# A change to a kernel

A Trainium2 kernel in raw Bass. Each change is traced through the code before it is run; then its result is given, and at the end why.

## The inputs

From the reference program:

~~~python
kernel_name = 'mk_prb_d1_jaxref_r8_db2e30'
~~~

The reference program's inputs, by name, type and shape:

~~~text
L0_attn_x: float32 [32, 256, 128]
L0_attn_ln1_g: float32 [128]
L0_attn_ln1_b: float32 [128]
L0_attn_ln2_g: float32 [128]
L0_attn_ln2_b: float32 [128]
L0_attn_rms_in_w: float32 [128]
L0_attn_Wq: float32 [128, 128]
L0_attn_Wk: float32 [128, 128]
L0_attn_Wv: float32 [128, 256]
L0_attn_conv_q_w: float32 [128, 4]
L0_attn_conv_k_w: float32 [128, 4]
L0_attn_conv_v_w: float32 [256, 4]
L0_attn_Wa: float32 [128, 4]
L0_attn_dt_bias: float32 [4]
L0_attn_A_log: float32 [4]
L0_attn_Wb: float32 [128, 4]
L0_attn_Wg: float32 [128, 256]
L0_attn_o_norm_w: float32 [64]
L0_attn_Wo: float32 [256, 128]
L0_attn_W2: float32 [128, 128]
L0_attn_b2: float32 [128]
L0_ffn_shared_up: float32 [2, 64, 128]
L0_ffn_shared_down: float32 [2, 128, 64]
L0_ffn_routed_up: float32 [16, 64, 128]
L0_ffn_routed_down: float32 [16, 128, 64]
L0_ffn_router_w: float32 [16, 128]
~~~

## The kernel

This version passes the check below. Parts that the changes do not touch are left out, as marked.

~~~python
from contextlib import ExitStack
import concourse.bass as bass
from concourse import mybir
F32 = mybir.dt.float32
BF16 = mybir.dt.bfloat16
ALU = mybir.AluOpType
ACT = mybir.ActivationFunctionType
AX = mybir.AxisListType
P = 128
T = 256
SEQ = 4
N = SEQ * T
TILES = N // P
HALF = 512
C = 32
NC_SEQ = T // C
NCH = N // C
H = 4
KD = 32
VD = 64
# ... lines 21 to 43 left out
def step_at(r, i, groups):
    s = NSTEPS * r + i - BEHIND
    return divmod(s, NSTEPS) if 0 <= s < groups * NSTEPS else None
def _jobs(groups):
# ... lines 48 to 50 left out
    def steps(r, places):
        mixed.extend(("up", *step_at(r, i, groups)) for i in places if step_at(r, i, groups))
# ... lines 53 to 58 left out
    for r in range(groups + 1):
# ... lines 60 to 68 left out
        if r == groups:
# ... lines 70 to 77 left out
        dense += [("pairs", r, q) for q in range(4)]
        dense += [("qkv", r, b, hf) for b in (2, 3) for hf in range(2)]
        if r + 1 < groups:
            features(r + 1)
        dense += [("mergeX", r)]
        if r + 1 < groups:
# ... lines 84 to 89 left out
def build(nc, x, consts, sel_in, wproj_in, wup_in, wdown_in, wo_in, w2_in, router_in, vecs_in, rowb_in,
          out, scr_a, scr_t):
    groups = x.shape[0] // N
    ctx = ExitStack()
    with ctx:
        def sb(name, shape, dt=F32):
            return ctx.enter_context(nc.sbuf_tensor(name, shape, dt))
        class Signal:
            def __init__(self, name, per, first=0):
                self.sem = ctx.enter_context(nc.semaphore(name))
                self.per, self.first = per, first
            def at(self, g, k):
                return g * self.per + (self.first + k)
# ... lines 103 to 135 left out
        fromst = sb("fromst", [P, NCH, C])
# ... lines 137 to 172 left out
        vtok = sb("vtok", [P, NCH, VD])
        egend = sb("egend", [P, NCH])
        state = sb("state", [P, SEQ, VD])
# ... lines 176 to 193 left out
        at, at_turned = am, brow[:, :, :]
# ... lines 195 to 214 left out
        dense, mixed = _jobs(groups)
# ... lines 216 to 233 left out
        rstd1_ready = Signal("rstd1_ready", 1)
        xn_ready = Signal("xn_ready", 1)
        xs_ready = Signal("xs_ready", 1)
        xx2_ready = Signal("residual_sum_ready", 1)
        xres_loaded = Signal("x_again_loaded", 16)
        hsq_ready = Signal("hsq_ready", 2)
        rms_ready = Signal("rms_ready", 1)
        hn_ready = Signal("hn_ready", 1)
        er_ready = Signal("router_exp_ready", 1)
        gate_ready = Signal("gate_ready", 1)
        gate_stored = Signal("gate_stored", 16)
        gate_loaded = [Signal(f"gates{n}_loaded", 32 * len(ROUTED) // DEPTH) for n in range(DEPTH)]
        hid_ready = Signal("hidden_gated", len(ROUTED))
        zexp_ready = Signal("zexp_ready", 2)
        gb_ready = Signal("decay_beta_ready", 1)
        conv_ready = Signal("conv_ready", 4)
        act_ready = Signal("act_ready", 4)
        sq_ready = Signal("qk_squares_ready", 2)
        rl2_ready = Signal("qk_scale_ready", 2)
        kq_ready = Signal("kq_ready", 2)
        mcum_ready = Signal("mcum_ready", 1)
        mask_ready = Signal("masked_decay_ready", 2)
        at_ready = Signal("at_ready", 4)
        at_stored = Signal("at_stored", 16)
        lane_ready = Signal("lanes_loaded", 64)
        inv_ready = Signal("inverse_ready", 1)
        inv_stored = Signal("inverse_stored", 16)
        tt_loaded = Signal("tt_loaded", 64)
        ttb_ready = Signal("ttb_ready", 1)
        at_turned_ready = Signal("at_turned_ready", 1)
        inv_turned_ready = Signal("inverse_turned_ready", 1)
# ... lines 265 to 270 stand in the diff
        ks_full = Signal("ks_full", NC_SEQ)
        r_ready = Signal("resid_ready", NC_SEQ)
        d_full = Signal("delta_full", NC_SEQ)
        d_ready = Signal("delta_ready", NC_SEQ)
        o_full = Signal("o_full", NC_SEQ)
        o_ready = Signal("o_ready", NC_SEQ)
        ds_full = Signal("state_sum_full", NC_SEQ)
        osq_ready = Signal("o_squares_ready", NC_SEQ)
        oms_ready = Signal("o_mean_ready", NC_SEQ)
        orr_ready = Signal("o_scale_ready", NC_SEQ)
        oT_ready = Signal("oT_ready", NC_SEQ)
        og_ready = Signal("og_ready", NC_SEQ)
        stats2 = Signal("stats2_ready", 1)
        rstd2_ready = Signal("rstd2_ready", 1)
        h2_ready = Signal("h2_ready", 1)
        def bank(g, name, *rest):
            return ps[:, bank_at[(name, g, *rest)][0], :]
        def room(g, name, *rest):
            job = (name, g, *rest)
            b, n = bank_at[job]
            assert ahead[b].pop(0) == job, job
            return free[b].sem, n + 1
        def filled(g, name, *rest):
            return full[bank_at[(name, g, *rest)][0]].sem
        def full_of(g, name, *rest):
            b, n = bank_at[(name, g, *rest)]
            return full[b].sem, n + 1
        def emptied(g, name, *rest):
            return free[bank_at[(name, g, *rest)][0]].sem
        def copied(g, name, *rest):
            b, n = bank_at[(name, g, *rest)]
# ... lines 302 to 317 left out
        def step(r, i):
            return step_at(r, i, groups)
        def hid_at(p, n):
            return (p * NSTEPS + n) % DEPTH
        last_p = groups - 1
        block = ctx.enter_context(nc.Block())
        @block.sync
        def _(sp):
# ... lines 326 to 362 left out
                    .then_inc(xres_loaded.sem, 16)
            def store_gate(g):
                sp.wait_ge(*copied(g, "gateT"))
                sp.dma_start(gate_scr[g % 2].rearrange("e t n -> (e t) n"), gateT[:]).then_inc(gate_stored.sem, 16)
            def load_gate(q, at_):
                hf, m = STEPS[ROUTED[at_]]
                if at_ == 0:
                    sp.wait_ge(gate_stored.sem, gate_stored.at(q, 16))
                before = q * len(ROUTED) + at_ - DEPTH
                if before >= 0:
                    sp.wait_ge(hid_ready.sem, before + 1)
                for e in range(2):
                    row = gate_scr[q % 2][2 * (m - 1) + e, 4 * hf:4 * hf + 4, :].rearrange("t n -> (t n)")
                    sp.dma_start(gates[e * (P // 2):(e + 1) * (P // 2), at_ % DEPTH, :],
                                 row.unsqueeze(0).broadcast_to([P // 2, HALF])) \
                        .then_inc(gate_loaded[at_ % DEPTH].sem, 16)
            def load_behind(r, i):
                if step(r, i) and step(r, i)[1] in ROUTED:
                    q, n = step(r, i)
                    q, at_ = divmod(q * len(ROUTED) + gated(n) - 1 + DEPTH, len(ROUTED))
                    if q < groups:
                        load_gate(q, at_)
            def round_(r):
                p, g = r - 1, r
                for i in range(NSTEPS):
                    if i == 1 and g + 1 < groups:
                        load_next(g)
                    if i == 3 and g < groups:
                        load_again(g)
                    if i == 4 and g < groups:
                        store_gate(g)
# ... lines 394 to 400 stand in the diff
                    if i == 13 and g < groups:
                        relayout_back(g)
                    load_behind(r, i)
            for r in range(groups + 1):
                round_(r)
            store(last_p)
            sp.wait_ge(y_stored.sem, 16 * groups + 1)
        @block.gpsimd
        def _(pool):
            def rsqrt_into(dst, src, tmp, eps, link):
                link(pool.tensor_tensor(tmp, src, k_(eps).broadcast_to(list(src.shape)), ALU.add))
                return pool.tensor_tensor(dst, tmp, k_(K_MHALF).broadcast_to(list(src.shape)), ALU.pow)
            def front(g, link):
                pool.wait_ge(stats1.sem, stats1.at(g, 1))
                pool.tensor_tensor(less[:, 0, :], mv[:, :, 0], k_(K_MONE).broadcast_to([P, TILES]), ALU.mult)
                link(rsqrt_into(rstd[:, :], mv[:, :, 1], lnw[:, 0, :], K_LNEPS, link))
                link(pool.tensor_tensor(lnw[:, 1, :], mv[:, :, 1], rstd[:, :], ALU.mult))
                link(pool.tensor_tensor(less[:, 1, :], less[:, 0, :], rstd[:, :], ALU.mult))
                link(pool.tensor_tensor(lnw[:, 2, :], lnw[:, 1, :], rstd[:, :], ALU.mult))
                rsqrt_into(rs2[:, :], lnw[:, 2, :], lnw[:, 3, :], K_LNEPS, link).then_inc(rstd1_ready.sem, 1)
            def masks(g):
                pool.wait_ge(conv_ready.sem, conv_ready.at(g, 2))
                pool.wait_ge(*copied(g, "decay", 1))
                pool.tensor_tensor(pmask, decay[:], bc_mid(cst[:, C_UPTO:C_UPTO + C], NCH), ALU.mult) \
                    .then_inc(mask_ready.sem, 1)
                pool.wait_ge(*copied(g, "brow", 1))
                pool.tensor_tensor(am, decay[:], brow[:], ALU.mult).then_inc(mask_ready.sem, 1)
            def out_norm(p, c, link):
                pool.wait_ge(oms_ready.sem, oms_ready.at(p, c + 1))
                rsqrt_into(orr[:, c::NC_SEQ], oms[:, c::NC_SEQ], omr[:, c::NC_SEQ], K_EPS, link) \
                    .then_inc(orr_ready.sem, 1)
            def out_gate(p, c):
                pool.wait_ge(oT_ready.sem, oT_ready.at(p, c + 1))
                for v2 in range(2):
                    ins = pool.tensor_tensor(bchunk(og, v2, c), bchunk(og, v2, c), bchunk(ogate, v2, c), ALU.mult)
# ... lines 436 to 447 left out
            def sums(p):
                if p + 2 < groups:
# ... lines 450 to 462 left out
            def round_(r):
                p, g, after = (q if 0 <= q < groups else None for q in (r - 1, r, r + 1))
                chain = [0]
                def link_b(ins):
# ... lines 467 to 469 left out
                for c in range(NC_SEQ):
                    if p is not None and c >= 1:
                        out_norm(p, c - 1, link_b)
# ... lines 473 to 481 left out
                if p is not None:
                    out_norm(p, NC_SEQ - 1, link_b)
# ... lines 484 to 490 left out
            for r in range(groups + 1):
                round_(r)
        @block.scalar
        def _(act):
# ... lines 495 to 543 left out
            def rms(g):
                act.preload_act_table_set("natural_log_exp_and_others")
# ... lines 546 to 549 left out
                    act.activation(half(rl[:, 0, :], hf), bank(g, "rms", hf), ACT.Ln, bias=k_(K_EPS)) \
                        .then_inc(emptied(g, "rms", hf), 1)
                act.wait_ge(*copied(g, "rms", 0))
                act.wait_ge(*copied(g, "rms", 1))
                act.activation(rl[:, 0, :], rl[:, 0, :], ACT.Exp, scale=-0.5).then_inc(rms_ready.sem, 1)
            def small_exps(g, link):
                act.preload_act_table_set("natural_log_exp_and_others")
                act.wait_ge(*copied(g, "router"))
                act.activation(er[:], lsh[:], ACT.Exp).then_inc(er_ready.sem, 1)
                act.wait_ge(*copied(g, "ab"))
                link(act.activation(zabs[:], zab[:], ACT.Abs))
                act.activation(zexp[:], zabs[:], ACT.Exp, scale=-1.0).then_inc(zexp_ready.sem, 1)
                act.wait_ge(zexp_ready.sem, zexp_ready.at(g, 1))
                act.activation(zln[:], zexp[:, :, 0:H], ACT.Ln, bias=k_(K_ONE)).then_inc(zexp_ready.sem, 1)
            def silu(g, b4):
                act.wait_ge(conv_ready.sem, conv_ready.at(g, b4 + 1))
                act.activation(conv[:, b4, :], conv[:, b4, :], ACT.Silu).then_inc(act_ready.sem, 1)
            def squares(g, b2):
                act.wait_ge(act_ready.sem, act_ready.at(g, b2 + 1))
                act.activation(sq[:, b2, :], conv[:, b2, :], ACT.Square).then_inc(sq_ready.sem, 1)
            def early(p, g, c):
                if c == 0 and g is not None:
                    project(g, 0)
                    if not g:
                        project(g, 1)
                if c == 1 and g:
                    project(g, 1)
                if c == 2:
                    if g is not None:
                        for hf in range(2):
                            act.wait_ge(*full_of(g, "brow", hf))
# ... lines 581 to 587 stand in the diff
                    take_gate(g)
                if c >= 6 and g is not None:
                    project(g, c - 4)
            def late(p, g, after, c, link):
                if c == 0:
                    if g is not None:
                        small_exps(g, link)
                    if p:
                        norm2(p - 1)
                if c in (1, 2) and g is not None:
                    silu(g, c - 1)
                    squares(g, c - 1)
                if c == 3 and g is not None:
                    exp_of(g, "fromstart", fromst)
                if c == 5 and after is not None:
                    normalise(after)
                if c == 6 and after is not None:
                    normalise_again(after)
            def take_gate(g):
                act.wait_ge(*full_of(g, "gateT"))
                if g:
                    act.wait_ge(gate_stored.sem, gate_stored.at(g - 1, 16))
                act.activation(gateT[:], bank(g, "gateT")[:, 0:P], ACT.Copy).then_inc(emptied(g, "gateT"), 1)
            def norms(g, b2):
                for hf in range(2):
                    act.wait_ge(*full_of(g, "l2", b2, hf))
                    act.activation(half(rl[:, b2, :], hf), bank(g, "l2", b2, hf), ACT.Ln,
                                   bias=k_(K_EPSQ if b2 == 0 else K_EPS)).then_inc(emptied(g, "l2", b2, hf), 1)
                act.wait_ge(*copied(g, "l2", b2, 0))
                act.wait_ge(*copied(g, "l2", b2, 1))
                act.activation(rl[:, b2, :], rl[:, b2, :], ACT.Exp, scale=-0.5).then_inc(rl2_ready.sem, 1)
            def keep_pt(p, g):
                act.wait_ge(*copied(g, "pairs", 3))
# ... lines 621 to 627 left out
            def gelu(r, i):
                if step(r, i):
                    p, n = step(r, i)
                    act.wait_ge(*full_of(p, "up", n))
# ... lines 632 to 634 left out
                    act.activation(hid[:, hid_at(p, n), :], bank(p, "up", n), ACT.Gelu).then_inc(emptied(p, "up", n), 1)
# ... lines 636 to 646 left out
            def o_copy(p, c):
                act.wait_ge(o_full.sem, o_full.at(p, c + 1))
                act.activation(bseq(o, c), by_seq(BANK_O), ACT.Copy).then_inc(o_ready.sem, 1)
            def o_squares(p, c):
                act.wait_ge(o_ready.sem, o_ready.at(p, c + 1))
                act.activation(bseq(on, c), bseq(o, c), ACT.Square, scale=VD ** -0.5).then_inc(osq_ready.sem, 1)
            def norm2(p):
                act.wait_ge(rstd2_ready.sem, rstd2_ready.at(p, 1))
                for t in range(TILES):
                    ins = act.activation(h2[:, t, :], x2[:, t, :], ACT.Identity, scale=rstd2[:, t:t + 1],
                                         bias=less2[:, 1, t:t + 1])
                ins.then_inc(h2_ready.sem, 1)
            def turned(p):
                act.wait_ge(xx2_ready.sem, xx2_ready.at(p, 1))
                act.wait_ge(*full_of(p, "h2T", 0))
                act.wait_ge(*full_of(p, "h2T", 1))
                for hf in range(2):
                    act.activation(half(h2T, hf), bank(p, "h2T", hf), ACT.Identity,
                                   scale=vecs[:, V_LN2G:V_LN2G + 1], bias=vecs[:, V_LN2B:V_LN2B + 1]) \
                        .then_inc(emptied(p, "h2T", hf), 1)
            def gelu2(p):
                for hf in range(2):
                    act.wait_ge(*full_of(p, "w2", hf))
                    act.activation(half(gelT, hf), bank(p, "w2", hf), ACT.Gelu, bias=vecs[:, V_B2:V_B2 + 1]) \
                        .then_inc(emptied(p, "w2", hf), 1)
            def round_(r):
                p, g, after = (q if 0 <= q < groups else None for q in (r - 1, r, r + 1))
                chain = [0]
                def link(ins):
                    chain[0] += 1
# ... lines 677 to 682 stand in the diff
                        gelu(r, 2 * c - 1)
                    if c != 3:
                        gelu(r, 2 * c)
                    early(p, g, c)
                    if p is not None:
                        o_copy(p, c)
                        o_squares(p, c)
                    if p and c == 1:
                        turned(p - 1)
                    if p and c == 2:
                        gelu2(p - 1)
                    if c == 2:
                        gelu(r, 5)
                    late(p, g, after, c, link)
                    if c == 3:
                        gelu(r, 6)
                gelu(r, 15)
                if after is not None:
                    features(after)
                gelu(r, 16)
                if after is not None:
                    feature_squares(after)
                gelu(r, 17)
                if g is not None:
                    merge(g)
                if after is not None:
                    rms(after)
                if g is not None:
                    silu(g, 2)
                    silu(g, 3)
# ... lines 713 to 724 left out
            for r in range(groups + 1):
                round_(r)
        @block.vector
        def _(dve):
# ... lines 729 to 733 left out
            def convolve(g, b4, link):
# ... lines 735 to 737 left out
                for i in range(PAD):
                    w = vecs[:, V_CONV + TAPS * b4 + i:V_CONV + TAPS * b4 + i + 1]
                    ins = dve.scalar_tensor_tensor(out=cv, in0=raw[b4][:, :, i:i + T], scalar=w, in1=cv,
# ... lines 741 to 784 left out
            def take_inverse(g, link):
                dve.wait_ge(*full_of(g, "mergeZ"))
                z = bank(g, "mergeZ").rearrange("p (c i) -> p c i", i=HB)
                ins = dve.tensor_tensor(ttb0[:, :, HB:C], ttb0[:, :, HB:C], z, ALU.subtract)
# ... lines 789 to 791 left out
            def early(p, g, after, c, link):
# ... lines 793 to 820 left out
                if c == 4:
                    pairs(g, (0, 1))
# ... lines 823 to 828 left out
            def late(p, g, c, link):
# ... lines 830 to 839 left out
                if c == 4:
                    pairs(g, (2, 3))
# ... lines 842 to 864 left out
            def scale(p, g):
# ... lines 866 to 870 left out
                dve.tensor_tensor(kg[:], chunks(conv[:, 1, :]), fromst[:], ALU.mult).then_inc(scaled_ready.sem, 1)
                dve.tensor_tensor(kend[:], kcol, bc_last(decay[:, :, C - 1], C), ALU.mult) \
                    .then_inc(scaled_ready.sem, 1)
                dve.tensor_tensor(qg[:], chunks(conv[:, 0, :]), fromst[:], ALU.mult).then_inc(scaled_ready.sem, 1)
            def scale_one(g, b2):
                dve.wait_ge(rl2_ready.sem, rl2_ready.at(g, b2 + 1))
                dve.tensor_tensor(conv[:, b2, :], conv[:, b2, :], rl[:, b2, :], ALU.mult) \
                    .then_inc(kq_ready.sem, 1)
            def keys_in_columns(g):
                dve.wait_ge(kq_ready.sem, kq_ready.at(g, 2))
                dve.transpose(kcol, chunks(conv[:, 1, :])).then_inc(kcol_ready.sem, 1)
            def pairs(g, quarters):
                dve.wait_ge(mask_ready.sem, mask_ready.at(g, 2))
                for q in quarters:
                    dve.wait_ge(*full_of(g, "pairs", q))
                    pr = bank(g, "pairs", q).rearrange("p (c n) -> p c n", n=2 * C)
                    eight = slice(8 * q, 8 * q + 8)
                    dve.tensor_tensor(at[:, eight, :], pr[:, :, C:2 * C], am[:, eight, :], ALU.mult) \
                        .then_inc(at_ready.sem, 1)
                    dve.tensor_tensor(pmask[:, eight, :], pr[:, :, 0:C], pmask[:, eight, :],
                                      ALU.mult).then_inc(emptied(g, "pairs", q), 1)
            def clear_lanes(p, link):
                if p:
                    dve.wait_ge(*full_of(p - 1, "w2", 1))
                link(dve.memset(lane_t, 0.0))
                link(dve.memset(raw_[:, LANE_T:LANE_T + N:C + 1], 1.0))
            def turn_pairs(g):
                dve.wait_ge(*copied(g, "brow", 1))
                dve.wait_ge(mask_ready.sem, mask_ready.at(g, 2))
                dve.transpose(bcol, brow[:]).then_inc(bcol_ready.sem, 1)
                dve.wait_ge(bcol_ready.sem, bcol_ready.at(g, 1))
                dve.wait_ge(at_ready.sem, at_ready.at(g, 4))
                dve.transpose(at_turned, at).then_inc(at_turned_ready.sem, 1)
            def to_columns(g):
                for v2 in range(2):
# ... lines 906 to 912 stand in the diff
                    at_ = gated(n) - 1
                    arrived = gate_loaded[at_ % DEPTH]
                    dve.wait_ge(arrived.sem, arrived.at(p, 32 * (at_ // DEPTH + 1)))
                    dve.wait_ge(*copied(p, "up", n))
                    h = hid[:, hid_at(p, n), :]
                    dve.tensor_tensor(h, h, gates[:, at_ % DEPTH, :], ALU.mult).then_inc(hid_ready.sem, 1)
            def add_ffn(p, hf):
                four = slice(4 * hf, 4 * hf + 4)
                dve.wait_ge(xres_loaded.sem, xres_loaded.at(p, 16))
                dve.wait_ge(down_done.sem, down_done.at(p, (hf + 1) * BLKS))
                xres = xres_[p % 3]
# ... lines 924 to 929 stand in the diff
                link(dve.tensor_tensor(sdec[:], state[:], bc_last(egend[:, c::NC_SEQ], VD), ALU.mult))
            def chunk_last(p, c):
                dve.wait_ge(ds_full.sem, ds_full.at(p, c + 1))
                dve.tensor_tensor(state[:], sdec[:], by_seq(*D), ALU.add).then_inc(s_ready.sem, 1)
            def out_mean(p, c):
                dve.wait_ge(osq_ready.sem, osq_ready.at(p, c + 1))
                dve.tensor_reduce(oms[:, c::NC_SEQ], bseq(on, c), AX.X, ALU.add).then_inc(oms_ready.sem, 1)
            def out_turn(p, c, link):
                dve.wait_ge(orr_ready.sem, orr_ready.at(p, c + 1))
                link(dve.tensor_tensor(bseq(on, c), bseq(o, c), bc_last(orr[:, c::NC_SEQ], VD), ALU.mult))
                for v2 in range(2):
                    ins = dve.transpose(bchunk(og, v2, c), bseq(on, c)[:, :, v2 * 32:v2 * 32 + 32])
                ins.then_inc(oT_ready.sem, 1)
            def residual(p):
                for hf in range(2):
                    four = slice(4 * hf, 4 * hf + 4)
                    dve.wait_ge(*full_of(p, "enc", hf))
                    dve.tensor_tensor(x2[:, four, :], tiles(bank(p, "enc", hf)), xn_[p % 3][:, four, :], ALU.add) \
                        .then_inc(emptied(p, "enc", hf), 1)
            def statistics2(p):
                for hf in range(2):
                    dve.wait_ge(*copied(p, "enc", hf))
                for t in range(TILES):
                    ins = dve.bn_stats(st2[:, t, :], x2[:, t, :])
                ins.then_inc(dve_p.sem, 1)
                dve.wait_ge(dve_p.sem, dve_p.at(p, 1))
                dve.memset(spare[:, 0:1], 0.0)
                for t in range(TILES):
                    last = dve.bn_aggr(mv2[:, t, :], st2[:, t, :])
                last.then_inc(stats2.sem, 1)
            def output(p):
                dve.wait_ge(xx2_ready.sem, xx2_ready.at(p, 1))
                for hf in range(2):
                    four = slice(4 * hf, 4 * hf + 4)
                    dve.wait_ge(*full_of(p, "final", hf))
                    xres = xres_[p % 3]
                    dve.tensor_tensor(xres[:, four, :], tiles(bank(p, "final", hf)), xres[:, four, :], ALU.add) \
                        .then_inc(emptied(p, "final", hf), 1)
            def inverse_step(j, link):
                left = HB - 1 - j
                m = lane_m[:, 0:2 * (j + 1) * left].rearrange("p (b l i) -> p b l i", b=2, i=left)
                row = diag_a[:, :, j:j + 1, j + 1:HB].broadcast_to([P, 2, j + 1, left])
                col = diag_t[:, :, 0:j + 1, j:j + 1].broadcast_to([P, 2, j + 1, left])
                link(dve.tensor_tensor(m, row, col, ALU.mult))
                return dve.tensor_tensor(diag_t[:, :, 0:j + 1, j + 1:HB], diag_t[:, :, 0:j + 1, j + 1:HB], m,
                                         ALU.subtract)
            def round_(r):
                p, g, after = (q if 0 <= q < groups else None for q in (r - 1, r, r + 1))
                chain = {"a": 0, "b": 0}
                def link_a(ins):
                    chain["a"] += 1
                    ins.then_inc(dve_a.sem, 1)
                    dve.wait_ge(dve_a.sem, dve_a.at(g, chain["a"]))
                def link_b(ins):
# ... lines 984 to 1006 stand in the diff
                        chunk_last(p, c)
                    if c != 3:
# ... lines 1009 to 1014 stand in the diff
                    out_turn(p, NC_SEQ - 2, link_b)
                    out_mean(p, NC_SEQ - 1)
                product(r, 15)
                if g is not None:
                    turn_inverse(g)
                    convolve(g, 3, link_a)
                if p is not None:
                    out_turn(p, NC_SEQ - 1, link_b)
# ... lines 1023 to 1033 stand in the diff
                    assert chain["b"] == dve_b.per, chain
                if after is not None:
                    new_hn(after)
                if g is None:
                    statistics2(p)
                    output(p)
            def weights():
                dve.wait_ge(loaded.sem, 144)
                dve.tensor_scalar(wproj[:], wproj_raw, vecs[:, V_RMS:V_RMS + 1], None, ALU.mult)
                dve.tensor_scalar(wo[:, 0, :], wo_raw[:, 0, :], vecs[:, V_ON0:V_ON0 + 1], None, ALU.mult)
                dve.tensor_scalar(wo[:, 1, :], wo_raw[:, 1, :], vecs[:, V_ON1:V_ON1 + 1], None, ALU.mult)
                dve.tensor_copy(ident_b[:], ident).then_inc(cst_ready.sem, 1)
                dve.wait_ge(cst_ready.sem, 3)
                dve.tensor_scalar(neg_a[:], exp_a[:], -1.0, None, ALU.mult).then_inc(cst_ready.sem, 1)
                dve.wait_ge(cst_ready.sem, 4)
            statistics(0)
            weights()
            new_hn(0)
            for r in range(groups + 1):
                round_(r)
        @block.tensor
        def _(pe):
            pe.wait_ge(loaded.sem, 144)
            pe.wait_ge(cst_ready.sem, 4)
            def one(g, job, lhs, rhs):
                pe.wait_ge(*room(g, *job))
                pe.matmul(bank(g, *job), lhs, rhs, start=True, stop=True).then_inc(filled(g, *job), 1)
            def turn(g, job, blocks):
                pe.wait_ge(*room(g, *job))
                for n, t in enumerate(blocks):
                    ins = pe.transpose(bank(g, *job)[:, n * P:(n + 1) * P], t, ident)
# ... lines 1065 to 1086 left out
            def slot(g, c):
                if c == 0:
                    pe.wait_ge(hn_ready.sem, hn_ready.at(g, 1))
                    project(g, 0)
                    if not g:
                        project(g, 1)
                    pe.wait_ge(*copied(g, "xnT", 0))
                    pe.wait_ge(*copied(g, "xnT", 1))
                    pe.wait_ge(*room(g, "router"))
                    for t in range(TILES):
                        ins = pe.matmul(bank(g, "router")[:, t * E:(t + 1) * E], xnT_[g % 2][:, t * P:(t + 1) * P], wrout[:],
                                        start=True, stop=True)
                    ins.then_inc(filled(g, "router"), 1)
                    pe.wait_ge(*room(g, "ab"))
                    for t in range(TILES):
                        ins = pe.matmul(bank(g, "ab")[:, t * 2 * H:(t + 1) * 2 * H], hn[:, t * P:(t + 1) * P],
                                        wproj[:, W_AB:W_AB + 2 * H], start=True, stop=True)
                    ins.then_inc(filled(g, "ab"), 1)
                if c == 1 and g:
                    project(g, 1)
                if c == 2:
                    pe.wait_ge(gb_ready.sem, gb_ready.at(g, 1))
                    for name, kind in (("grow", 0), ("brow", 1)):
                        for hf in range(2):
                            turn(g, (name, hf), [gb[:, kind, t].rearrange("p h r -> p (h r)")
                                                 for t in range(4 * hf, 4 * hf + 4)])
                if c == 3:
                    pe.wait_ge(mcum_ready.sem, mcum_ready.at(g, 1))
                    sums_of(g, "decay", C_LATER)
                    for b2 in range(2):
                        pe.wait_ge(sq_ready.sem, sq_ready.at(g, b2 + 1))
                        col = (C_HEADQ, C_HEAD)[b2]
                        for hf in range(2):
# ... lines 1120 to 1126 stand in the diff
                mc = mcum.rearrange("p c i -> p (c i)")
                for hf in range(2):
                    one(g, (name, hf), cst[:, col:col + P], half(mc, hf))
            def pairs(g, quarters):
                pe.wait_ge(kq_ready.sem, kq_ready.at(g, 2))
                for q in quarters:
                    pe.wait_ge(*room(g, "pairs", q))
                    hold()
                    for n in range(8):
                        cols = slice((8 * q + n) * C, (8 * q + n + 1) * C)
                        ins = heads(n, bank_at[("pairs", g, q)][0], 2 * C, lambda r: conv[r, 1, cols],
                                    lambda r: conv[r, 0:2, cols], True, True)
                    ins.then_inc(filled(g, "pairs", q), 1)
            def merge(g, part):
                if part == 0:
                    pe.wait_ge(at_turned_ready.sem, at_turned_ready.at(g, 1))
                    pe.wait_ge(inv_turned_ready.sem, inv_turned_ready.at(g, 1))
                    pe.wait_ge(*room(g, "mergeX"))
                    hold()
                for c in range(part * NCH // 4, (part + 1) * NCH // 4):
                    ins = heads(c, bank_at[("mergeX", g)][0], HB, lambda r: at_turned[r, c, :],
                                lambda r: ttb0[r, c, HB:C], True, True)
                if part == 3:
                    ins.then_inc(filled(g, "mergeX"), 1)
            def merge_last(g, part):
                if part == 0:
                    pe.wait_ge(*copied(g, "mergeX"))
                    pe.wait_ge(*room(g, "mergeZ"))
                    hold()
                for c in range(part * NCH // 4, (part + 1) * NCH // 4):
                    ins = heads(c, bank_at[("mergeZ", g)][0], HB,
# ... lines 1158 to 1166 left out
            def up(r, i):
                if step(r, i):
                    p, n = step(r, i)
                    hf, m = STEPS[n]
                    one(p, ("up", n), wup[:, m, :], half(xnT_[p % 2], hf))
            def down(r, i):
                if step(r, i):
                    p, n = step(r, i)
                    hf, m = STEPS[n]
                    if m == 0:
                        pe.wait_ge(*copied(p, "up", n))
# ... lines 1178 to 1187 left out
            def chunk_first(p, c):
                if c == 0:
                    if p:
                        pe.wait_ge(s_ready.sem, s_ready.at(p, 0))
                        pe.wait_ge(o_ready.sem, o_ready.at(p, 0))
                    pe.wait_ge(scaled_ready.sem, scaled_ready.at(p, 3))
                pe.wait_ge(s_ready.sem, s_ready.at(p, c + 1))
                if c == 0:
                    hold()
                for b in range(SEQ):
                    ins = heads(b, BANK_CHAIN, VD, lambda r: kg[r, b * NC_SEQ + c, :],
                                lambda r: state[r, b, :], True, True)
                ins.then_inc(ks_full.sem, 1)
                if c:
                    pe.wait_ge(o_ready.sem, o_ready.at(p, c))
                for b in range(SEQ):
                    heads(b, BANK_O, VD, lambda r: qg[r, b * NC_SEQ + c, :], lambda r: state[r, b, :],
                          b == 0, False)
# ... lines 1206 to 1221 left out
                                lambda r: delta[r, b, :], True, True, at_=1)
                ins.then_inc(ds_full.sem, 1)
                for b in range(SEQ):
                    ins = heads(b, BANK_O, VD, lambda r: pt[r, b * NC_SEQ + c, :],
                                lambda r: delta[r, b, :], False, True)
                ins.then_inc(o_full.sem, 1)
            def project_out(p, hf):
                pe.wait_ge(og_ready.sem, og_ready.at(p, NC_SEQ))
                pe.wait_ge(*room(p, "enc", hf))
                for n in range(4):
                    t = 4 * hf + n
                    for v2 in range(2):
                        ins = pe.matmul(bank(p, "enc", hf)[:, n * P:(n + 1) * P], og[:, v2, t * P:(t + 1) * P],
                                        wo[:, v2, :], start=(v2 == 0), stop=(v2 == 1))
                ins.then_inc(filled(p, "enc", hf), 1)
            def turn_h2(p):
                pe.wait_ge(h2_ready.sem, h2_ready.at(p, 1))
                for hf in range(2):
                    turn(p, ("h2T", hf), [h2[:, t, :] for t in range(4 * hf, 4 * hf + 4)])
            def project_w2(p):
                for hf in range(2):
                    pe.wait_ge(*copied(p, "h2T", hf))
                    one(p, ("w2", hf), w2[:], half(h2T, hf))
            def turn_out(p):
                for hf in range(2):
                    pe.wait_ge(*copied(p, "w2", hf))
                    turn(p, ("final", hf), [gelT[:, t * P:(t + 1) * P] for t in range(4 * hf, 4 * hf + 4)])
            def round_(r):
                p, g, after = (q if 0 <= q < groups else None for q in (r - 1, r, r + 1))
                for c in range(NC_SEQ):
# ... lines 1252 to 1267 stand in the diff
                        project_w2(p - 1)
                    if p and c == 5:
# ... lines 1270 to 1282 stand in the diff
                    features(after)
                if g is None:
                    up(r, 16)
                    up(r, 17)
                    down(r, 14)
                    down(r, 15)
                    project_out(p, 0)
                    project_out(p, 1)
                else:
                    up(r, 16)
                    merge(g, 0)
                    up(r, 17)
                    merge(g, 1)
                    down(r, 14)
                    merge(g, 2)
                    down(r, 15)
                    merge(g, 3)
                    if after is not None:
                        rms(after)
                    merge_last(g, 0)
                    out_gates(g, 0, 0)
                    merge_last(g, 1)
                    out_gates(g, 0, 1)
                    merge_last(g, 2)
                    if p is not None:
                        project_out(p, 0)
                    merge_last(g, 3)
                    if p is not None:
                        project_out(p, 1)
                    out_gates(g, 1, 0)
                    out_gates(g, 1, 1)
# ... lines 1314 to 1319 left out
            for r in range(groups + 1):
# ... lines 1321 to 1384 left out
~~~

## The check

Each version is built for the chip and then run in the instruction-level simulator with its race detector on. The run must end, and the outputs must be finite and agree with the reference within bounds. A version can fail by a data race, a semaphore race, a deadlock, NaN or inf, wrong values, a read of memory that it has not written, or a refusal by the build. The simulator fills memory that was never written with NaN and refuses most reads of bytes that still belong to an earlier tile.

## Change 1, to the kernel above

~~~diff
--- before.py
+++ after.py
@@ -265,6 +265,7 @@
         scaled_ready = Signal("scaled_kq_ready", 3)
         kcol_ready = Signal("kcol_ready", 1)
         pt_ready = Signal("pt_ready", 1)
+        vtok_ready = Signal("values_in_columns_ready", 1)
         down_done = Signal("down_done", 2 * BLKS)
         y_evac = Signal("ffn_added", 2, 1)
         s_ready = Signal("state_ready", 1 + NC_SEQ)
@@ -394,7 +395,7 @@
                         if g == 0:
                             for at_ in range(DEPTH):
                                 load_gate(0, at_)
-                    if i == 8 and g < groups:
+                    if i == 9 and g < groups:
                         relayout(g)
                     if i == 11 and p >= 1:
                         store(p - 1)
@@ -581,7 +582,6 @@
                             act.activation(brow[:, 16 * hf:16 * hf + 16, :], chunks(bank(g, "brow", hf)), ACT.Copy) \
                                 .then_inc(emptied(g, "brow", hf), 1)
                 if c == 3 and g is not None:
-                    act.preload_act_table_set("natural_log_exp_and_others")
                     exp_of(g, "decay", decay)
                     norms(g, 0)
                     norms(g, 1)
@@ -677,6 +677,8 @@
                     ins.then_inc(act_a.sem, 1)
                     act.wait_ge(act_a.sem, act_a.at(g, chain[0]))
                 for c in range(NC_SEQ):
+                    if g is not None and c == 3:
+                        act.preload_act_table_set("natural_log_exp_and_others")
                     if p is not None:
                         delta_copy(p, c)
                     if c and c != 3:
@@ -906,7 +908,7 @@
                     dve.wait_ge(act_ready.sem, act_ready.at(g, 3 + v2))
                     dve.transpose(vtok[:, :, v2 * 32:v2 * 32 + 32], chunks(conv[:, 2 + v2, :]))
                 dve.wait_ge(*copied(g, "fromstart", 1))
-                dve.tensor_copy(egend[:], fromst[:, :, C - 1])
+                dve.tensor_copy(egend[:], fromst[:, :, C - 1]).then_inc(vtok_ready.sem, 1)
             def product(r, i):
                 if step(r, i) and step(r, i)[1] in ROUTED:
                     p, n = step(r, i)
@@ -924,6 +926,8 @@
                 dve.tensor_tensor(xres[:, four, :], tiles(ps[:, BANK_Y, :]), xres[:, four, :], ALU.add) \
                     .then_inc(y_evac.sem, 1)
             def chunk_first(p, c, link):
+                if c == 0:
+                    dve.wait_ge(vtok_ready.sem, vtok_ready.at(p, 1))
                 dve.wait_ge(ks_full.sem, ks_full.at(p, c + 1))
                 dve.tensor_tensor(resid[:], bseq(vtok, c), by_seq(*KS), ALU.subtract).then_inc(r_ready.sem, 1)
                 dve.wait_ge(s_ready.sem, s_ready.at(p, c + 1))
@@ -984,23 +988,21 @@
                     chain["b"] += 1
                     ins.then_inc(dve_b.sem, 1)
                     dve.wait_ge(dve_b.sem, dve_b.at(p, chain["b"]))
+                if p is not None:
+                    chunk_first(p, 0, link_b)
                 for c in range(NC_SEQ):
-                    if p is not None:
-                        chunk_first(p, c, link_b)
+                    if c == 4:
+                        product(r, 6)
+                    if c:
+                        product(r, 2 * c - 1)
                     if p and c == 0:
                         statistics2(p - 1)
                     if p is not None and c:
                         out_mean(p, c - 1)
-                    if p is not None and c == 5:
-                        add_ffn(p, 1)
                     if g is not None:
                         early(p, g, after, c, link_a)
                     if p is not None and c == 1:
                         add_ffn(p, 0)
-                    if c == 4:
-                        product(r, 6)
-                    if c:
-                        product(r, 2 * c - 1)
                     if p is not None:
                         if c >= 2:
                             out_turn(p, c - 2, link_b)
@@ -1009,6 +1011,10 @@
                         product(r, 2 * c)
                     if p and c == 5:
                         output(p - 1)
+                    if p is not None and c + 1 < NC_SEQ:
+                        chunk_first(p, c + 1, link_b)
+                    if p is not None and c == 4:
+                        add_ffn(p, 1)
                     if g is not None:
                         late(p, g, c, link_a)
                 if p is not None:
@@ -1023,11 +1029,11 @@
                 product(r, 16)
                 if g is not None:
                     scale(p, g)
+                    dve.memset(state[:], 0.0).then_inc(s_ready.sem, 1)
                 product(r, 17)
                 if g is not None:
                     take_inverse(g, link_a)
                     to_columns(g)
-                    dve.memset(state[:], 0.0).then_inc(s_ready.sem, 1)
                     assert chain["a"] == dve_a.per, chain
                 if p is not None:
                     residual(p)
@@ -1120,7 +1126,7 @@
                             one(g, ("l2", b2, hf), cst[:, col:col + P], half(sq[:, b2, :], hf))
                     turn_gate(g)
                 if c == 4:
-                    pairs(g, (0, 1))
+                    pairs(g, (0,))
                 if c >= 6:
                     project(g, c - 4)
             def sums_of(g, name, col):
@@ -1252,16 +1258,18 @@
                     if p is not None:
                         chunk_first(p, c)
                     up(r, 2 * c)
+                    if g is not None and c == 5:
+                        pairs(g, (3,))
                     if p is not None:
                         chunk_middle(p, c)
                     if g is not None:
                         slot(g, c)
-                    if c >= 6:
+                    if c >= 4:
                         down(r, 2 * c - 2)
+                    if g is not None and c == 4:
+                        pairs(g, (1,))
                     if p is not None:
                         chunk_last(p, c)
-                    if g is not None and c == 4:
-                        pairs(g, (2,))
                     if p and c == 1:
                         turn_h2(p - 1)
                     if p and c == 2:
@@ -1270,13 +1278,13 @@
                         turn_out(p - 1)
                     if c == 1:
                         down(r, -1)
-                    if c < 6:
+                    if c < 4:
                         down(r, 2 * c - 2)
                     if g is not None and c == 3:
                         sums_of(g, "fromstart", C_HEAD)
+                    up(r, 2 * c + 1)
                     if g is not None and c == 4:
-                        pairs(g, (3,))
-                    up(r, 2 * c + 1)
+                        pairs(g, (2,))
                     if c:
                         down(r, 2 * c - 1)
                 if after is not None:
~~~

### Trace

1. Hunks in order.
- New semaphore `vtok_ready`, 1 per group.
- SP: `relayout(g)` moves from i=8 to i=9.
- ACT: the Ln/Exp table preload leaves `early` at c=3 and goes to the top of iteration 3.
- DVE `to_columns`: the `egend` copy now increments `vtok_ready`, and `chunk_first` waits for it at c=0.
- DVE round: `chunk_first(p, 0)` stands before the loop and `chunk_first(p, c + 1)` after `product(r, 2 * c)`. Odd products and product 6 come before `early`. `add_ffn(p, 1)` moves from c=5 to the end of c=4.
- DVE: `memset(state)` moves from after `to_columns` to after `scale`.
- PE: pairs 0 stays in slot 4, pairs 1 follows down(6), pairs 2 follows up(9), and pairs 3 goes to c=5 after up(10). down(2c-2) comes before `chunk_last` for c=4 and c=5 too.

2. State memset. `s_ready` has per = 1 + 8 = 9. PE waits `s_ready.at(p, 1)` = 9p+1, which the memset supplies. That wait used to imply that take_inverse, vtok and egend were done, and now it implies only `scale`. Which readers relied on it? PE `chunk_first` reads kg, qg and state. kg and qg are covered by `scaled_ready.at(p, 3)`, and state by the memset's own increment. vtok and egend are read by DVE in `chunk_first`, which now waits `vtok_ready.at(p, 1)` = p+1. The increment sits on the `egend` copy, which follows both vtok transposes in DVE's strict FIFO, so the wait also separates the egend write from its read in `sdec`.

3. ttb0 is written by `take_inverse`, now after the memset. The `ttb` made from it is read by PE's chunk_middle, whose lines are left out. `resid` carries `r_ready`, incremented only after DVE has passed `vtok_ready`, which follows take_inverse in DVE order. A chunk_middle that consumes resid must wait for that count, so `ttb` appears covered; the exact wait is not printed.

4. Does the earlier memset overwrite state that PE still reads? The last state readers are the ks and o matmuls of chunk 7. `chunk_last(p, 7)` waited `ds_full`, issued after them on PE, and matmuls complete in program order. The memset comes later still on DVE. The next group's PE start also waits `s_ready.at(p, 0)` = 9p and `o_ready.at(p, 0)`, so the KS/D region and BANK_O are drained. This closes.

5. DVE `chunk_first` by hand. Before the loop: `ks_full` 8p+1, resid, `s_ready` 9p+1, sdec. Iteration 0: chunk_last(0) gives 9p+2, then chunk_first(1) waits ks_full 8p+2 and s_ready 9p+2. Iteration 4: chunk_last(4) gives 9p+6, and chunk_first(5) wants 9p+6. Iteration 6: chunk_first(7) wants 9p+8, given by chunk_last(6). Iteration 7: the guard `c + 1 < NC_SEQ` stops it, so there are eight calls as before. The `dve_b` count is unchanged, and `link_b` is defined above the first call. Overwriting resid(c) is safe because ds_full(c) comes after the matmul that read it. sdec is read by chunk_last(c), whose `s_ready` increment is waited on before the new sdec write.

6. Cycle question: DVE now waits for PE's chunk_first(c+1) before `late(c)`. PE must finish iteration c without needing late(c).
- c=1 and c=2: PE needs `gb_ready` in slot 2 and `mcum_ready` in slot 3, both after that iteration's chunk_first. Work in late(1) or late(2) can still supply them.
- c=4: late(4) drains pairs 2 and 3. PE issues pairs 2 before chunk_first(5) and pairs 3 after it. With two or more banks for pairs, the only pairs whose drain they can need are 0 and 1, which DVE `early(4)` drains before chunk_first(5). DVE then reaches late(4) and finds pairs 3 issued in PE iteration 5 before chunk_middle.
- c=0: slot 0 needs room for router and ab, and up(1) needs room. The drains of router and ab and the bank map are in left-out lines. If one of those rooms depended on late(0), there would be a cycle; nothing printed shows that.

7. Products before `early`. At c=4 PE runs pairs 0, down(6), pairs 1. `early(4)` on DVE waits pairs 1, so product(6) must precede it, and the diff puts product(6) there. product(7) needs gelu(7), which follows ACT's delta_copy(4). That needs PE chunk_middle(4), fed by chunk_first(4) at the end of DVE iteration 3. The path is open. At c=3 product(5) needs gelu(5), issued by ACT in iteration 2 before its late part. At c=2 product(3) needs gelu(3), behind ACT's silu(g, 0), hence behind convolve 0 on DVE. That call is in left-out lines; placed by late(1) it is fine. At c=1 product(1) needs gelu(1), behind small_exps, which needs the router and ab drains; placed in iteration 0 they are fine.

8. `add_ffn(p, 1)` at the end of c=4 waits all 2*BLKS downs of p. At the old place it preceded product(9), so the last gated down of p could be no later than 8. down(7) is in PE iteration 4. Even down(8), in iteration 5, is preceded only by chunk_first(5), up(10), pairs 3, chunk_middle and slot(5). pairs 3 needs the drain of early(4), and r_ready(5) is already given. No need of late(4) shows. xres slots and BANK_Y keep their order: `y_evac` still counts half 0 then half 1.

9. Bank order. `room` asserts `ahead[b].pop(0) == job`. `_jobs` puts pairs 0..3 in `dense` before qkv 2 and 3, and ups in `mixed`. The new PE order keeps pairs 0,1,2,3 and up 8,9,10, and project(2) still starts at c=6. Only interleaving between the lists changes, so the assertion holds if they own separate banks. down writes BANK_Y. `hold()` is still called once per pairs quarter; its body is left out.

10. Does the later pairs 3 meet an overwritten operand? It reads conv 0 and 1, whose last writer is scale_one under `kq_ready.at(g, 2)`. Later printed uses in the round only read them. pmask and am are touched by DVE only after `full_of(pairs, q)`.

11. SP: relayout at i=9 falls after load_behind(8), which waits at most for product(8) in DVE iteration 4, before late(4). relayout's likely need, the last of the four `at_ready` increments, comes from late(4), and none of DVE's waits up to there needs a load behind relayout on the printed lines. ACT: the preload at c=3 precedes delta_copy, o_copy (Copy) and Square, which the Trainium skill page on ScalarE treats as cheap fillers present in every set ("ScalarE: Activation LUTs" names copy). gelu(6) follows late(3), so no Gelu lies between preload and Exp.

12. Weighing. No printed line gives a race or a cycle. The riskiest new access is the vtok/egend read in chunk_first(p, 0), closed by `dve.wait_ge(vtok_ready.sem, vtok_ready.at(p, 1))`. The residual risk is a deadlock in iterations 0 to 2 through unseen drains in early and late. The forecast is a pass.

Verdict before the run: it passes the check (chance of passing: 77 in 100).

### Result

The version passed the check. It also gave the right result on a Trainium2 chip.

## Why change 1 passed

A near version failed with a data race:

~~~text
RaceCondition: Single-core race (core 0)
READ(vtok) without proper synchronization with prior op WRITE(vtok) which is DVE instruction #165, but this READ is only synchronized with DVE instructions through #163.
Prior Instruction I-3624 : DVE StreamTranspose wait:S[act_ready]>=3 out=[dt.float32@vtok_set:[[2048, 128], [64, 32], [1, 32]]] in=[dt.float32@conv_set+2048:[[4096, 128], [1, 1024]]] 
Current Instruction I-3634 : DVE TensorTensor wait:S[ks_full]>=1 out=[dt.float32@resid_set:[[256, 128], [1, 256]]] in=[dt.float32@vtok_set:[[2048, 128], [512, 4], [1, 64]], dt.float32@ps_set+3072:[[4096, 128], [1, 256]]] op=AluOpType.subtract  update:S[resid_ready]++1
~~~

From that version to this one:

~~~diff
--- before.py
+++ after.py
@@ -266,4 +266,5 @@
         kcol_ready = Signal("kcol_ready", 1)
         pt_ready = Signal("pt_ready", 1)
+        vtok_ready = Signal("values_in_columns_ready", 1)
         down_done = Signal("down_done", 2 * BLKS)
         y_evac = Signal("ffn_added", 2, 1)
@@ -908,5 +909,5 @@
                     dve.transpose(vtok[:, :, v2 * 32:v2 * 32 + 32], chunks(conv[:, 2 + v2, :]))
                 dve.wait_ge(*copied(g, "fromstart", 1))
-                dve.tensor_copy(egend[:], fromst[:, :, C - 1])
+                dve.tensor_copy(egend[:], fromst[:, :, C - 1]).then_inc(vtok_ready.sem, 1)
             def product(r, i):
                 if step(r, i) and step(r, i)[1] in ROUTED:
@@ -926,4 +927,6 @@
                     .then_inc(y_evac.sem, 1)
             def chunk_first(p, c, link):
+                if c == 0:
+                    dve.wait_ge(vtok_ready.sem, vtok_ready.at(p, 1))
                 dve.wait_ge(ks_full.sem, ks_full.at(p, c + 1))
                 dve.tensor_tensor(resid[:], bseq(vtok, c), by_seq(*KS), ALU.subtract).then_inc(r_ready.sem, 1)
~~~

The weakest place is DVE's first read of `vtok` and `egend` in `chunk_first(p, 0)`. In the passing kernel, `dve.memset(state[:], 0.0)` followed `to_columns(g)`. Its `s_ready` increment reached PE's `chunk_first`, and DVE's `ks_full` wait brought that order back. Change 1 moves the memset ahead of `take_inverse` and `to_columns`, so that chain no longer covers `vtok`.

The near version shows the loss. I-3624, the `vtok` transpose at `act_ready`>=3, is DVE instruction #165. The subtract I-3634, at `ks_full`>=1 (group 0, chunk 0), is ordered only with DVE through #163.

Here the `egend` copy, issued after both transposes, increments `vtok_ready`, and `dve.wait_ge(vtok_ready.sem, vtok_ready.at(p, 1))` stands before the subtract. The rule is in the message and in the VectorE page: the queue's order and the DRAIN do not make a same-engine read-after-write safe, while a semaphore does. The later chunks read the same completed buffers after that wait.

The trace in hindsight. The forecast was right. Step 2 decided it: it saw what the old `s_ready` wait implied and closed it with `vtok_ready`.

Step 11 is false in "Square, which the Trainium skill page on ScalarE treats as cheap fillers present in every set". The fillers named there are relu, copy, identity and abs; Square is not named. At c=3 `o_squares` also runs after `early`, so it follows the `decay` Exp.

Steps 3, 6, 7, 9 and 11 rested in part on left-out lines: chunk_middle, the early and late drains, the bank map, relayout. The pass settles the doubts for these inputs: no deadlock, no bank-order assertion, no race over `ttb`.

To carry over. When a DVE instruction whose increment served as the completion signal for earlier DVE writes is moved ahead of them, list every later DVE read that relied on it, and check that a semaphore set after those writes is waited on before the first read.
